# A change to a kernel

A Trainium2 kernel in raw Bass. Each change is traced through the code before it is run; then its result is given, and at the end why.

## The inputs

From the reference program:

~~~python
kernel_name = 'mk_conv_seq_d1_conv_nhwc64_3acdc1'
_drawn_inputs = setup_inputs
def setup_inputs(seed: int = 0):
    np.random.seed(seed)
    _w = jnp.asarray
    def _rec_inputs():
        import jax
        import jax.numpy as jnp
        _gk = jax.random.key(seed)
        x = -0.000125 + 0.9999 * jax.random.normal(jax.random.fold_in(_gk, 1), (8, 128, 512, 64), jnp.float32)
        return x
    x = _rec_inputs()
    def _L0_conv_setup():
        import jax, jax.numpy as jnp
        import numpy as np
        B, C, N, T = (8, 128, 512, 64)
        key = jax.random.key(seed)
        ks = jax.random.split(key, 16)
        s = 0.05
        return {'x': jax.random.normal(ks[0], (B, C, N, T), jnp.float32), 'W_w': jax.random.normal(ks[1], (C, C), jnp.float32) * s, 'W_b': jax.random.normal(ks[2], (C,), jnp.float32) * s, 'conv_w': jax.random.normal(ks[3], (C, C), jnp.float32) * s, 'conv_b': jax.random.normal(ks[4], (C,), jnp.float32) * s, 'theta': jax.random.normal(ks[5], (C, C), jnp.float32) * s, 'memory': jax.random.normal(ks[6], (N, C), jnp.float32) * s, 'a_vec': jax.random.uniform(ks[7], (2 * C, 1), jnp.float32) * s, 'cw': jax.random.normal(ks[8], (N, N), jnp.float32) * s, 'cwa': jax.random.normal(ks[9], (N, N), jnp.float32) * s, 'fc_w': jax.random.normal(ks[10], (1, 2), jnp.float32) * s, 'fc_b': jax.random.normal(ks[11], (1,), jnp.float32) * s, 'emb': jax.random.normal(ks[12], (1, C, N, 1), jnp.float32), 'cheb': jax.random.normal(ks[13], (1, N, N), jnp.float32)}
    _L0_conv_all = _L0_conv_setup()
    _L0_conv_in = {k: v for k, v in _L0_conv_all.items() if k in ('W_w', 'W_b', 'conv_w', 'conv_b', 'theta', 'memory', 'a_vec', 'cw', 'cwa', 'fc_w', 'fc_b', 'emb', 'cheb', )}
    del _L0_conv_all
    return {
        "x": x,
        "L0_conv_W_w": _L0_conv_in["W_w"],
        "L0_conv_W_b": _L0_conv_in["W_b"],
        "L0_conv_conv_w": _L0_conv_in["conv_w"],
        "L0_conv_conv_b": _L0_conv_in["conv_b"],
        "L0_conv_theta": _L0_conv_in["theta"],
        "L0_conv_memory": _L0_conv_in["memory"],
        "L0_conv_a_vec": _L0_conv_in["a_vec"],
        "L0_conv_cw": _L0_conv_in["cw"],
        "L0_conv_cwa": _L0_conv_in["cwa"],
        "L0_conv_fc_w": _L0_conv_in["fc_w"],
        "L0_conv_fc_b": _L0_conv_in["fc_b"],
        "L0_conv_emb": _L0_conv_in["emb"],
        "L0_conv_cheb": _L0_conv_in["cheb"],
    }
def setup_inputs(seed=0):
    import zlib
    import numpy as np
    out = dict(_drawn_inputs(seed))
    spreads = {}
    factors = {'L0_conv_W_w': 7.439,
     'L0_conv_W_b': 4.09,
     'L0_conv_conv_w': 3.678,
     'L0_conv_theta': 3.4,
     'L0_conv_memory': 200.0,
     'L0_conv_a_vec': 8.0,
     'L0_conv_cw': 8.0,
     'L0_conv_cwa': 200.0,
     'L0_conv_fc_w': 200.0,
     'L0_conv_conv_b': 8.0}
    for name, (base, spread) in spreads.items():
        noise = np.random.default_rng([zlib.crc32(name.encode()), seed]).standard_normal(out[name].shape)
        drawn = base * np.exp(spread * noise) if base else spread * noise
        out[name] = jnp.asarray(drawn.astype(out[name].dtype))
    for name, factor in factors.items():
        out[name] = (out[name] * factor).astype(out[name].dtype)
    return out
~~~

## The kernel

This version passes the check below. Parts that the changes do not touch are left out, as marked.

~~~python
from contextlib import ExitStack
import numpy as np
import concourse.bass as bass
from concourse import mybir
F32 = mybir.dt.float32
F32R = mybir.dt.float32r
I32 = mybir.dt.int32
ALU = mybir.AluOpType
ACT = mybir.ActivationFunctionType
AX = mybir.AxisListType
B, C, N, T = 8, 128, 512, 64
P = 128
NT = N // P
KEEP = int(N * 0.8)
SCALE = float(np.float32(1.0) / np.sqrt(np.float32(C)))
BODY = 8
TURNS = T // BODY
LOOP_TURNS = 4
HALF = NT // 2
PAIRS = BODY // 2
POOL_PAIRS = 3
SPAN = PAIRS + POOL_PAIRS
POOL_ADDS = {0: 0, 1: 1, 2: 2, 4: 3, 5: 4, 6: 5}
SEARCHES = 6
BITS = (LOOP_TURNS + 1) * SEARCHES
SLOTS = BITS + SEARCHES
FIRST = BODY - SEARCHES
ENOUGH = 2 * KEEP - 1 - N
ZBUF = 4
BIG = 2.0 * N
CHMIX0, ZSUM0, ZL0, NODE0, SCALED0, ROW0, RELU0, SUMS0 = 2, 2, 1, 4, 2, 2, 1, 1
STEPS = 50
def build(nc, x, w_nat, w_t, w_b, theta_t, conv_t, conv_b, mem_t, a_vec, cw, cwa, fc, emb, bits_f, bits_i, cand0, out):
    with ExitStack() as ctx:
        def sb(name, shape, dt=F32):
            return ctx.enter_context(nc.sbuf_tensor(name, shape, dt))
        def ps(name, shape):
            return ctx.enter_context(nc.psum_tensor(name, shape, F32))
        def sem(name):
            return ctx.enter_context(nc.semaphore(name))
# ... lines 41 to 46 left out
        adj_hi = sb("adj_hi", [P, NT, N], F32R)
        adj_lo = sb("adj_lo", [P, NT, N], F32R)
        prob = sb("prob", [P, NT, N])
        work = sb("work", [P, NT, 2, N])
        cw_sb = sb("cw_sb", [P, NT, N])
        cwa_sb = sb("cwa_sb", [P, NT, N])
        x_hi = sb("x_hi", [P, 2, N], F32R)
        x_lo = sb("x_lo", [P, 2, N], F32R)
        zsum = sb("zsum", [P, NT, P])
        z_hi = sb("z_hi", [P, ZBUF, NT, P], F32R)
        z_lo = sb("z_lo", [P, ZBUF, NT, P], F32R)
        scaled = sb("scaled", [P, 2, N])
        hT = sb("hT", [P, N])
# ... lines 60 to 66 left out
        mixT = sb("mixT", [P, P])
        pT = sb("pT", [P, P])
        p_split = sb("p_split", [P, 2, P], F32R)
        pb_row = sb("pb_row", [P, P])
        wb_sb = sb("wb_sb", [P, 1])
        wb_t = sb("wb_t", [P, 1])
        cb_sb = sb("cb_sb", [P, 1])
# ... lines 74 to 93 left out
        lsum = sb("lsum", [P, NT])
        lrec = sb("lrec", [P, NT])
# ... lines 96 to 98 left out
        ps_mix = [ps(f"ps_mix{i}", [P, 2 * N]) for i in range(2)]
        ps_out = [ps(f"ps_out{i}", [P, N]) for i in range(2)]
# ... lines 101 to 103 left out
        pair_out = [sem(f"pair_out{i}") for i in range(PAIRS)]
        staged_d = [sem(f"staged_d{i}") for i in range(PAIRS)]
        staged_p = [sem(f"staged_p{i}") for i in range(PAIRS)]
        pre = sem("pre")
        pre_sb = sem("pre_sb")
        xh_ready = sem("xh_ready")
        xl_ready = sem("xl_ready")
        chmix_done = sem("chmix_done")
        zpart = sem("zpart")
        zsum_ready = sem("zsum_ready")
        zh_ready = sem("zh_ready")
        zl_ready = sem("zl_ready")
        node_done = sem("node_done")
        scaled_ready = sem("scaled_ready")
        row_done = sem("row_done")
# ... lines 119 to 133 left out
        logit_sum = sem("logit_sum")
        lneg_ready = sem("lneg_ready")
        lexp_done = sem("lexp_done")
        lrec_ready = sem("lrec_ready")
        prob_ready = sem("prob_ready")
        counted = sem("counted")
        missed = sem("missed")
# ... lines 141 to 143 left out
        balanced = sem("balanced")
        masked = sem("masked")
        ahi_ready = sem("ahi_ready")
        alo_dve = sem("alo_dve")
        alo_pool = sem("alo_pool")
        dve_step = sem("dve_step")
        N_CONST = 16 * 15
        MAKE_START = [0, 3, 6, 9]
        MASK_START = [0, 3, BODY, BODY + 3]
        PROJECT_H, PROJECT_WH = BODY + 2, BODY + 4
        def at(start, u, offset):
            return [i for i in range(NT) if start[i] + offset == u]
        def cands(k):
            return k + (1 if isinstance(k, int) and k < SEARCHES else 2)
        block = ctx.enter_context(nc.Block())
        @block.sync
        def _(sp):
            def load_x(g_pair, s):
                sp.dma_start(x_in[:, s, :, :], x_flat[g_pair]).then_inc(pair_in[s], 16)
            x_flat = x.rearrange("b q c k n -> (b q) c k n")
            o_flat = out.rearrange("b q c k n -> (b q) c k n")
            def stream_d(r, turn, s):
                sp.dma_start(stage_d[:, s, :, :], x[r, turn * SPAN + s]).then_inc(staged_d[s], 16)
            def stream_p(r, turn, s):
                sp.dma_start(stage_p[:, s, :, :], x[r, turn * SPAN + (PAIRS + s)]).then_inc(staged_p[s], 16)
            def stream_last(r, s):
                sp.dma_start(stage_p[:, s, :, :], x[r, LOOP_TURNS * SPAN + s]).then_inc(staged_p[s], 16)
            def summed(r, turn, s):
                sp.wait_ge(sums_d, r * (T // 2) + turn * BODY + (2 * s + 2 + SUMS0))
                sp.nop(nofuse=True)
                if s < POOL_PAIRS:
                    sp.wait_ge(sums_p, r * (T // 2) + turn * (2 * POOL_PAIRS) + (2 * s + 2 + SUMS0))
                sp.nop(nofuse=True)
            def next_stream(r, turn, s):
                summed(r, turn, s)
                stream_d(r, turn + 1, s)
                if s < POOL_PAIRS:
                    stream_p(r, turn + 1, s)
            def last_stream(r, s):
                if s < POOL_PAIRS:
                    summed(r, LOOP_TURNS - 1, s)
                stream_last(r, s)
# ... lines 186 to 189 left out
            for dst, src in ((w_sb, w_nat), (wT_sb, w_t), (thT_sb, theta_t), (cvT_sb, conv_t), (memT_sb, mem_t),
                             (emb_sb, emb), (wb_sb, w_b), (cb_sb, conv_b), (a_sb, a_vec), (bitf_sb, bits_f),
                             (biti_sb, bits_i), (cand0_sb, cand0)):
                sp.dma_start(dst[:, :], src).then_inc(consts_in, 16)
            sp.dma_start(fc_sb[:, :], fc.to_broadcast([P, 3])).then_inc(consts_in, 16)
            with sp.Fori(0, LOOP_TURNS - 1) as turn:
                for s in range(PAIRS):
# ... lines 197 to 203 left out
            def move(g_pair, s, last=False):
                sp.wait_ge(row_done, g_pair * 2 + (2 * s + 2 + ROW0))
                sp.dma_start(o_flat[g_pair + s], o_out[:, s, :, :]).then_inc(pair_out[s], 16)
                if not last:
                    load_x(g_pair + (PAIRS + s), s)
            def batch(b, main, sums, last=False):
                g_pair = b * (T // 2)
                r = b + 2
                if sums:
                    sp.wait_ge(sums_d, r * (T // 2) + SUMS0)
                    sp.nop(nofuse=True)
                    sp.wait_ge(sums_p, r * (T // 2) + SUMS0)
                    sp.nop(nofuse=True)
                    for s in range(PAIRS):
                        stream_d(r, 0, s)
                        if s < POOL_PAIRS:
                            stream_p(r, 0, s)
                if main:
                    for k in range(2):
                        for s in range(PAIRS):
                            move(g_pair + k * PAIRS, s)
                if sums or main:
                    with sp.Fori(0, LOOP_TURNS - 1) as turn:
                        for s in range(PAIRS):
                            if main:
                                move(g_pair + turn * PAIRS + 2 * PAIRS, s)
                            if sums:
                                next_stream(r, turn, s)
                for k in (5, 6, 7):
                    for s in range(PAIRS):
                        if main:
                            move(g_pair + k * PAIRS, s, last and k == 7)
                        if sums and k == 5:
                            last_stream(r, s)
# ... lines 238 to 245 left out
        def _(pe):
            pe.sem_inc(chmix_done, CHMIX0)
            pe.sem_inc(node_done, NODE0)
            pe.wait_ge(consts_in, N_CONST)
            nc.tensor.matmul(ps_adj[:, 0, 0:P], thT_sb[:, :], cvT_sb[:, :], start=True, stop=True).then_inc(pre, 1)
            pe.wait_ge(pre_sb, 1)
            nc.tensor.matmul(ps_adj[:, 1, 0:P], w_sb[:, :], mixT[:, :], start=True, stop=True).then_inc(pre, 1)
            pe.wait_ge(pre_sb, 2)
            nc.tensor.matmul(ps_adj[:, 0, 0:P], wb_sb[:, 0:1].to_broadcast([P, P]), mixT[:, :], start=True, stop=True).then_inc(pre, 1)
            pe.wait_ge(pre_sb, 5)
            def project_h(r):
                pe.wait_ge(sums_d, r * (T // 2) + (T // 2 + SUMS0))
                pe.wait_ge(sums_p, r * (T // 2) + (T // 2 + SUMS0))
                pe.wait_ge(relu_done, r * NT + RELU0)
                nc.tensor.matmul(ps_adj[:, 0, :], wT_sb[:, :], xs_d[:, :], start=True, stop=False)
                nc.tensor.matmul(ps_adj[:, 0, :], wT_sb[:, :], xs_p[:, :], start=False, stop=True).then_inc(h_ps, 1)
            def project_wh(r):
                pe.wait_ge(h_sb, r + 1)
                nc.tensor.matmul(ps_adj[:, 1, :], a_sb[:, 1:2].to_broadcast([P, P]), hT[:, :], start=True, stop=True)
                for i in range(NT):
                    last = nc.tensor.matmul(ps_adj[:, 0, i:i + 1], hT[:, i * P:(i + 1) * P], a_sb[:, 0:1], start=True, stop=True)
                last.then_inc(wh_ps, 1)
            def scores(a, i):
                if i == 0:
                    pe.wait_ge(erow_ready, a + 1)
                    pe.wait_ge(wh1_ready, a + 1)
                else:
                    pe.wait_ge(relu_done, a * NT + i + RELU0)
                h_i = hT[:, i * P:(i + 1) * P]
                nc.tensor.matmul(ps_adj[:, 0, :], h_i, memT_sb[:, :], start=True, stop=True)
                nc.tensor.matmul(ps_adj[:, 1, :], h_i, hT[:, :], start=True, stop=True).then_inc(s_done, 1)
            def make(a, u):
                for i in at(MAKE_START, u, 0):
                    scores(a, i)
            def project(r, u):
                if u == PROJECT_H:
                    project_h(r)
                if u == PROJECT_WH:
                    project_wh(r)
            def channel_mix(g, u):
                pe.wait_ge(xl_ready, g + (u + 1))
                pe.wait_ge(zsum_ready, g + (u - 1 + ZSUM0))
                o = ps_mix[u % 2]
                for i in range(NT):
                    c = i * 2 * P
                    nc.tensor.matmul(o[:, c:c + 2 * P], x_hi[:, u % 2, i * P:(i + 1) * P], p_split[:, :, :].rearrange("p s d -> p (s d)"), start=True, stop=False)
                    last = nc.tensor.matmul(o[:, c:c + P], x_lo[:, u % 2, i * P:(i + 1) * P], p_split[:, 0, :], start=False, stop=True)
                last.then_inc(chmix_done, 1)
            def node_mix(b, g, u, first=False):
                pe.wait_ge(zl_ready, g + (u + 1 + ZL0))
                pe.wait_ge(scaled_ready, g + (u - 1 + SCALED0))
                o = ps_out[u % 2][:, :]
                for i in range(NT):
                    if first:
                        if i < NT - 1:
                            pe.wait_ge(alo_dve, b * (NT - 1) + (i + 1))
                        else:
                            pe.wait_ge(alo_pool, b + 1)
                    nc.tensor.matmul(o, z_hi[:, u % ZBUF, i, :], adj_hi[:, i, :], start=i == 0, stop=False)
                    nc.tensor.matmul(o, z_hi[:, u % ZBUF, i, :], adj_lo[:, i, :], start=False, stop=False)
                    last = nc.tensor.matmul(o, z_lo[:, u % ZBUF, i, :], adj_hi[:, i, :], start=False, stop=i == NT - 1)
                last.then_inc(node_done, 1)
            def turn_of(b, g, main, side, k=None, last=False):
                for u in range(BODY):
                    if main and not (last and u >= BODY - 2):
                        channel_mix(g, u + 2)
                    side(u)
                    if main:
                        node_mix(b, g, u, first=k == 0 and u == 0)
            def batch(b, main, adjacency, sums, last=False):
                a, r, g = b + 1, b + 2, b * T
                for k in range(2):
                    turn_of(b, g + k * BODY, main, lambda u: adjacency and make(a, u + k * BODY), k)
                if main:
                    with pe.Fori(0, LOOP_TURNS) as turn:
                        turn_of(b, g + turn * BODY + 2 * BODY, main, lambda u: None)
                for k in range(2):
                    turn_of(b, g + (6 + k) * BODY, main, lambda u: sums and project(r, u + k * BODY), last=last and k == 1)
# ... lines 324 to 333 left out
        def _(act):
            act.wait_ge(pre, 1)
            nc.scalar.copy(mixT[:, :], ps_adj[:, 0, 0:P]).then_inc(pre_sb, 1)
            act.wait_ge(pre, 2)
            nc.scalar.copy(pT[:, :], ps_adj[:, 1, 0:P]).then_inc(pre_sb, 1)
            act.wait_ge(pre_sb, 2)
            nc.scalar.copy(p_split[:, 0, :], pT[:, :]).then_inc(pre_sb, 1)
            nc.scalar.mul(wb_t[:, :], wb_sb[:, :], float(T))
            act.wait_ge(pre, 3)
            nc.scalar.copy(pb_row[:, :], ps_adj[:, 0, 0:P]).then_inc(pre_sb, 1)
            act.sem_inc(relu_done, RELU0)
            act.wait_ge(pre_sb, 5)
            def take_h(r):
                act.wait_ge(h_ps, r + 1)
                nc.scalar.activation(hT[:, :], ps_adj[:, 0, :], ACT.Identity, bias=wb_t[:, 0:1]).then_inc(h_sb, 1)
            def take_e(r):
                act.wait_ge(wh_ps, r + 1)
                nc.scalar.copy(e_row[:, :], ps_adj[:, 1, :]).then_inc(erow_ready, 1)
            def exps(a, i):
                act.wait_ge(smax_ready, a * NT + (i + 1))
                w = work[:, i, :, :]
                nc.scalar.activation(w.rearrange("p s m -> p (s m)"), ps_adj[:, :, :].rearrange("p s m -> p (s m)"), ACT.Relu, scale=SCALE).then_inc(relu_done, 1)
                act.wait_ge(relu_done, a * NT + (i + 1 + RELU0))
                nc.scalar.activation(w[:, 0, :], w[:, 0, :], ACT.Exp, bias=sneg[:, i, 0:1], accum_out=ssum[:, i, 0:1])
                nc.scalar.activation(w[:, 1, :], w[:, 1, :], ACT.Exp, bias=sneg[:, i, 1:2], accum_out=ssum[:, i, 1:2]).then_inc(exp_done, 1)
            def row_exp(a, i):
                act.wait_ge(lneg_ready, a * NT + (i + 1))
                nc.scalar.activation(prob[:, i, :], prob[:, i, :], ACT.Exp, bias=lneg[:, i:i + 1], accum_out=lsum[:, i:i + 1]).then_inc(lexp_done, 1)
            def normalise(a, i):
                act.wait_ge(lrec_ready, a * NT + (i + 1))
                nc.scalar.mul(prob[:, i, :], prob[:, i, :], lrec[:, i:i + 1]).then_inc(prob_ready, 1)
            def make(a, u):
                for i in at(MAKE_START, u, 1):
                    exps(a, i)
                for i in at(MAKE_START, u, 5):
                    row_exp(a, i)
                for i in at(MAKE_START, u, 6):
                    normalise(a, i)
                if u >= BODY + FIRST:
                    search(a, u - BODY - FIRST, range(HALF))
            def search(a, k, tiles):
                act.wait_ge(cand_ready, a * (SLOTS + 2) + cands(k))
                for i in tiles:
                    last = nc.scalar.activation(sign[:, i, :], prob[:, i, :], ACT.Sign, bias=cand[:, i:i + 1].bitcast(F32), accum_out=count[:, i:i + 1])
                last.then_inc(counted, 1)
            def mask(a, r, u, sums):
                for i in at(MASK_START, u, 1):
                    act.wait_ge(kth_ready, a * NT + (i + 1))
                    nc.scalar.activation(sign[:, i, :], prob[:, i, :], ACT.Sign, bias=kth_neg[:, i:i + 1], accum_out=balance[:, i:i + 1]).then_inc(signed, 1)
                    act.wait_ge(signed, a * NT + (i + 1))
                    nc.scalar.activation(work[:, i, 1, :], sign[:, i, :], ACT.Square, accum_out=unequal[:, i:i + 1]).then_inc(balanced, 1)
                if sums and u == PROJECT_H:
                    take_h(r)
                if sums and u == PROJECT_WH:
                    take_e(r)
                if FIRST <= u < BODY:
                    search(a, BITS + u - FIRST, range(HALF, NT))
            def split_adj(b):
                act.wait_ge(node_done, b * T + NODE0)
                for i in range(NT):
                    act.wait_ge(masked, b * NT + (i + 1))
                    nc.scalar.copy(adj_hi[:, i, :], prob[:, i, :]).then_inc(ahi_ready, 1)
            def split_x(g, u, turns):
                if u % 2 == 0:
                    act.wait_ge(pair_in[u // 2 % PAIRS], (turns + u // BODY) * 16 + 16)
                act.wait_ge(chmix_done, g + (u - 1 + CHMIX0))
                nc.scalar.copy(x_hi[:, u % 2, :], x_in[:, u // 2 % PAIRS, u % 2, :]).then_inc(xh_ready, 1)
            def split_z(g, u):
                act.wait_ge(zsum_ready, g + (u + 1 + ZSUM0))
                act.wait_ge(node_done, g + (u + 1 - ZBUF + NODE0))
                nc.scalar.copy(z_hi[:, u % ZBUF, :, :], zsum[:, :, :]).then_inc(zh_ready, 1)
            def turn_of(b, g, turns, main, side, k=None, last=False):
                for u in range(BODY):
                    if main:
                        if not (last and u >= BODY - 1):
                            split_z(g, u + 1)
                        if k == 0 and u == 0:
                            split_adj(b)
                        if not (last and u >= BODY - 3):
                            split_x(g, u + 3, turns)
                    side(u)
            def batch(b, main, adjacency, sums, last=False):
                a, r, g, n = b + 1, b + 2, b * T, b * TURNS
                for k in range(2):
                    turn_of(b, g + k * BODY, n + k, main, lambda u: adjacency and make(a, u + k * BODY), k)
                with act.Fori(0, LOOP_TURNS) as turn:
                    turn_of(b, g + turn * BODY + 2 * BODY, n + turn + 2, main, lambda u: adjacency and u >= FIRST and search(a, turn * SEARCHES + (SEARCHES + u - FIRST), range(NT)))
                for k in range(2):
                    turn_of(b, g + (6 + k) * BODY, n + 6 + k, main, lambda u: adjacency and mask(a, r, u + k * BODY, sums), last=last and k == 1)
            take_h(0)
            take_e(0)
            batch(-1, False, True, True)
            for u in range(2):
                split_x(0, u, 0)
            split_z(0, 0)
            split_x(0, 2, 0)
            with act.Fori(0, B - 2) as b:
                batch(b, True, True, True)
            batch(B - 2, True, True, False)
            batch(B - 1, True, False, False, last=True)
        @block.gpsimd
        def _(pool):
            pool.sem_inc(row_done, ROW0)
# ... lines 437 to 439 left out
            def clear(r):
                if not (isinstance(r, int) and r == 0):
                    pool.wait_ge(h_ps, r)
                    pool.nop(nofuse=True)
                nc.gpsimd.memset(xs_p[:, :], 0.0).then_inc(cleared_p, 1)
            def add(n, slot_half):
                pool.wait_ge(sums_p, n + SUMS0)
                nc.gpsimd.tensor_tensor(xs_p[:, :], xs_p[:, :], stage_p[:, slot_half // 2, slot_half % 2, :], ALU.add).then_inc(sums_p, 1)
            def add_time(r, turn, u):
                if u in POOL_ADDS:
                    j = POOL_ADDS[u]
                    if j == 0:
                        pool.wait_ge(cleared_p, r + 1)
                    if j % 2 == 0:
                        pool.wait_ge(staged_p[j // 2], r * (16 * (LOOP_TURNS + 1)) + turn * 16 + 16)
                    add(r * (T // 2) + turn * (2 * POOL_PAIRS) + j, j)
            def add_last(r, u):
                if u % 2 == 0:
                    fills = LOOP_TURNS + 1 if u // 2 < POOL_PAIRS else 1
                    pool.wait_ge(staged_p[u // 2], r * (16 * fills) + 16 * fills)
                add(r * (T // 2) + (T // 2 - BODY + u), u)
            def make(a, u):
                for i in at(MAKE_START, u, 3):
                    pool.wait_ge(attn_ready, a * NT + (i + 1))
                    w0 = work[:, i, 0, :]
                    nc.gpsimd.tensor_tensor(w0, w0, cwa_sb[:, i, :], ALU.mult).then_inc(weighted, 1)
                    pool.wait_ge(weighted, a * NT + (i + 1))
                    nc.gpsimd.tensor_tensor(prob[:, i, :], prob[:, i, :], w0, ALU.add).then_inc(logit_sum, 1)
            def split_adj(b):
                pool.wait_ge(ahi_ready, b * NT + NT)
                nc.gpsimd.tensor_tensor(adj_lo[:, NT - 1, :], prob[:, NT - 1, :], adj_hi[:, NT - 1, :], ALU.subtract).then_inc(alo_pool, 1)
            def split_x(g, u):
                pool.wait_ge(xh_ready, g + (u + 1))
                nc.gpsimd.tensor_tensor(x_lo[:, u % 2, :], x_in[:, u // 2 % PAIRS, u % 2, :], x_hi[:, u % 2, :], ALU.subtract).then_inc(xl_ready, 1)
            def add_skip(g, u, turns):
                if u % 2 == 0:
                    pool.wait_ge(pair_out[u // 2], turns * 16 + 16)
                pool.wait_ge(scaled_ready, g + (u + 1 + SCALED0))
                nc.gpsimd.tensor_tensor(o_out[:, u // 2, u % 2, :], scaled[:, u % 2, :], x_in[:, u // 2, u % 2, :], ALU.add).then_inc(row_done, 1)
            def turn_of(b, g, turns, main, side, k=None, last=False):
                for u in range(BODY):
                    if main:
                        if k == 0 and u == 0:
                            split_adj(b)
                        if not (last and u >= BODY - 4):
                            split_x(g, u + 4)
                        add_skip(g, u, turns)
                    side(u)
            def batch(b, main, adjacency, sums, last=False):
                a, r, g, n = b + 1, b + 2, b * T, b * TURNS
                if sums:
                    clear(r)
                for k in range(2):
                    turn_of(b, g + k * BODY, n + k, main, lambda u: adjacency and make(a, u + k * BODY), k)
                if main or sums:
                    with pool.Fori(0, LOOP_TURNS) as turn:
                        turn_of(b, g + turn * BODY + 2 * BODY, n + turn + 2, main, lambda u: sums and add_time(r, turn, u))
                for k in range(2):
                    turn_of(b, g + (6 + k) * BODY, n + 6 + k, main, lambda u: sums and k == 0 and add_last(r, u), last=last and k == 1)
# ... lines 499 to 512 left out
        def _(dve):
            V = nc.vector
            dve.sem_inc(zsum_ready, ZSUM0)
            dve.sem_inc(zl_ready, ZL0)
            dve.sem_inc(scaled_ready, SCALED0)
            dve.sem_inc(sums_d, SUMS0)
            V.memset(one[:, :], 1.0).then_inc(dve_step, 1)
            steps = [0]
            def step(instruction):
                steps[0] += 1
                instruction.then_inc(dve_step, 1)
                return steps[0]
            def after(a, n):
                dve.wait_ge(dve_step, a * STEPS + (n + 1))
            def clear(r):
                if not (isinstance(r, int) and r == 0):
                    dve.wait_ge(h_ps, r)
                V.memset(xs_d[:, :], 0.0).then_inc(cleared_d, 1)
            def add_time(r, turn, u):
                if u % 2 == 0:
                    dve.wait_ge(staged_d[u // 2], r * (16 * LOOP_TURNS) + turn * 16 + 16)
                if u == 0:
                    dve.wait_ge(cleared_d, r + 1)
                dve.wait_ge(sums_d, r * (T // 2) + turn * BODY + (u + SUMS0))
                V.tensor_tensor(xs_d[:, :], xs_d[:, :], stage_d[:, u // 2, u % 2, :], ALU.add).then_inc(sums_d, 1)
            def take_wh1(r):
                dve.wait_ge(wh_ps, r + 1)
                V.tensor_copy(wh1[:, :], ps_adj[:, 0, 0:NT]).then_inc(wh1_ready, 1)
            def score_max(a, i):
                dve.wait_ge(s_done, a * NT + (i + 1))
                after(a, step(V.tensor_reduce(smax[:, i, :], ps_adj[:, :, :], AX.X, ALU.max)))
                V.tensor_scalar(sneg[:, i, :], smax[:, i, :], 0.0, -SCALE, ALU.max, ALU.mult).then_inc(smax_ready, 1)
            def attention(a, i, main):
                dve.wait_ge(exp_done, a * NT + (i + 1))
                if i == 0:
                    if main:
                        dve.wait_ge(alo_dve, a * (NT - 1))
                        dve.wait_ge(alo_pool, a)
                    dve.wait_ge(erow_ready, a + 1)
                    dve.wait_ge(wh1_ready, a + 1)
                w0, w1 = work[:, i, 0, :], work[:, i, 1, :]
                n = step(V.reciprocal(coef[:, i, :], ssum[:, i, :]))
                step(V.scalar_tensor_tensor(prob[:, i, :], e_row[:, :], wh1[:, i:i + 1], cw_sb[:, i, :], ALU.add, ALU.mult))
                after(a, n)
                after(a, step(V.tensor_tensor(coef[:, i, :], coef[:, i, :], fc_sb[:, 0:2], ALU.mult)))
                after(a, step(V.tensor_scalar(w1, w1, coef[:, i, 1:2], fc_sb[:, 2:3], ALU.mult, ALU.add)))
                V.scalar_tensor_tensor(w0, w0, coef[:, i, 0:1], w1, ALU.mult, ALU.add).then_inc(attn_ready, 1)
            def row_max(a, i):
                dve.wait_ge(logit_sum, a * NT + (i + 1))
                after(a, step(V.tensor_reduce(lmax[:, i:i + 1], prob[:, i, :], AX.X, ALU.max)))
                V.tensor_scalar(lneg[:, i:i + 1], lmax[:, i:i + 1], -1.0, None, ALU.mult).then_inc(lneg_ready, 1)
            def make(a, u, main):
                for i in at(MAKE_START, u, 0):
                    score_max(a, i)
                for i in at(MAKE_START, u, 2):
                    attention(a, i, main)
                for i in at(MAKE_START, u, 4):
                    row_max(a, i)
                for i in at(MAKE_START, u, 5):
                    dve.wait_ge(lexp_done, a * NT + (i + 1))
                    V.reciprocal(lrec[:, i:i + 1], lsum[:, i:i + 1]).then_inc(lrec_ready, 1)
                if u == BODY + 1:
                    start_search(a, 0)
                if u >= BODY + FIRST:
                    search(a, u - BODY - FIRST, [(0, u - BODY - FIRST)])
                if u == 2 * BODY - 1:
                    start_search(a, 1)
            def start_search(a, half):
                c = slice(half * HALF, half * HALF + HALF)
                dve.wait_ge(prob_ready, a * NT + half * HALF + HALF)
                V.tensor_copy(cand[:, c], cand0_sb[:, c]).then_inc(cand_ready, 1)
            def search(a, k, halves):
                dve.wait_ge(counted, a * SLOTS + k + 1)
                for half, bit in halves:
                    c = slice(half * HALF, half * HALF + HALF)
                    last = V.tensor_scalar(miss[:, c], count[:, c], float(ENOUGH), bitf_sb[:, bass.ds(bit, 1)], ALU.is_lt, ALU.mult)
                last.then_inc(missed, 1)
                dve.wait_ge(missed, a * SLOTS + k + 1)
                for half, bit in halves:
                    c = slice(half * HALF, half * HALF + HALF)
                    last = V.scalar_tensor_tensor(cand[:, c], miss[:, c], biti_sb[:, bass.ds(bit + 1, 1)], cand[:, c], ALU.bitwise_xor, ALU.bitwise_xor)
                last.then_inc(cand_ready, 1)
            def mask(a, r, u, sums):
# ... lines 596 to 600 left out
                for i in at(MASK_START, u, 0):
                    p, w = prob[:, i, :], work[:, i, 0, :]
                    after(a, step(V.scalar_tensor_tensor(w, p, thr[:, i:i + 1], p, ALU.is_lt, ALU.add)))
                    after(a, step(V.tensor_reduce(kth[:, i:i + 1], w, AX.X, ALU.min)))
                    V.tensor_scalar(kth_neg[:, i:i + 1], kth[:, i:i + 1], -1.0, None, ALU.mult).then_inc(kth_ready, 1)
                for i in at(MASK_START, u, 2):
                    w, squares = work[:, i, 0, :], work[:, i, 1, :]
# ... lines 608 to 611 left out
                for i in at(MASK_START, u, 3):
                    p, w = prob[:, i, :], work[:, i, 0, :]
                    after(a, steps[0])
                    after(a, step(V.scalar_tensor_tensor(w, sign[:, i, :], BIG, w, ALU.mult, ALU.add)))
                    V.scalar_tensor_tensor(p, w, ties_neg[:, i:i + 1], p, ALU.is_ge, ALU.mult).then_inc(masked, 1)
                if FIRST <= u < BODY:
                    search(a, BITS + u - FIRST, [(1, BITS - SEARCHES + u - FIRST)])
                if sums and u == PROJECT_WH:
                    take_wh1(r)
            def split_adj(b):
                for i in range(NT - 1):
                    dve.wait_ge(ahi_ready, b * NT + (i + 1))
                    V.tensor_tensor(adj_lo[:, i, :], prob[:, i, :], adj_hi[:, i, :], ALU.subtract).then_inc(alo_dve, 1)
            def sum_z(g, u):
                v = ps_mix[u % 2][:, :].rearrange("p (i s d) -> p i s d", i=NT, s=2)
                dve.wait_ge(chmix_done, g + (u + 1 + CHMIX0))
                dve.wait_ge(zl_ready, g + (u + ZL0))
                V.tensor_tensor(zsum[:, :, :], v[:, :, 1, :], pb_row[:, :].rearrange("p (o d) -> p o d", o=1).to_broadcast([P, NT, P]), ALU.add).then_inc(zpart, 1)
                dve.wait_ge(zpart, g + (u + 1))
                V.tensor_tensor(zsum[:, :, :], v[:, :, 0, :], zsum[:, :, :], ALU.add).then_inc(zsum_ready, 1)
            def split_z(g, u):
                dve.wait_ge(zh_ready, g + (u + 1))
                V.tensor_tensor(z_lo[:, u % ZBUF, :, :], zsum[:, :, :], z_hi[:, u % ZBUF, :, :], ALU.subtract).then_inc(zl_ready, 1)
            def scale_out(g, u):
                dve.wait_ge(node_done, g + (u + 1 + NODE0))
                dve.wait_ge(row_done, g + (u - 1 + ROW0))
                V.scalar_tensor_tensor(scaled[:, u % 2, :], ps_out[u % 2][:, :], cb_sb[:, 0:1], emb_sb[:, :], ALU.add, ALU.mult).then_inc(scaled_ready, 1)
            def turn_of(b, g, main, side, k=None, last=False):
                for u in range(BODY):
                    z = main and not (last and u >= BODY - 2)
                    if main and k == 0 and u == 0:
                        split_adj(b)
                    if z:
                        sum_z(g, u + 2)
                    side(u)
                    if z:
                        split_z(g, u + 2)
                    if main:
                        scale_out(g, u)
            def batch(b, main, adjacency, sums, last=False):
                a, r, g = b + 1, b + 2, b * T
                steps[0] = 0
                if sums:
                    clear(r)
                for k in range(2):
                    turn_of(b, g + k * BODY, main, lambda u: adjacency and make(a, u + k * BODY, main), k)
                with dve.Fori(0, LOOP_TURNS) as turn:
                    def side(u):
                        if sums:
                            add_time(r, turn, u)
                        if adjacency and u >= FIRST:
                            first, second = turn * SEARCHES + (SEARCHES + u - FIRST), turn * SEARCHES + (u - FIRST)
                            search(a, first, [(0, first), (1, second)])
                    turn_of(b, g + turn * BODY + 2 * BODY, main, side)
                for k in range(2):
                    turn_of(b, g + (6 + k) * BODY, main, lambda u: adjacency and mask(a, r, u + k * BODY, sums), last=last and k == 1)
                assert steps[0] == (STEPS if adjacency else 0), steps
            clear(0)
            with dve.Fori(0, LOOP_TURNS) as turn:
                for u in range(BODY):
                    add_time(0, turn, u)
            dve.wait_ge(pre_sb, 4)
            V.tensor_tensor(p_split[:, 1, :], pT[:, :], p_split[:, 0, :], ALU.subtract).then_inc(pre_sb, 1)
            take_wh1(0)
            batch(-1, False, True, True)
            for u in range(2):
                sum_z(0, u)
# ... lines 679 to 683 left out
def kernel(**inputs):
# ... lines 685 to 689 left out
    data = [
# ... lines 691 to 703 left out
        ("bits_f", np.tile(pow2.astype(np.float32), (P, 1))),
        ("bits_i", np.tile(pow2.astype(np.int32), (P, 1))),
# ... lines 706 to 709 left out
    for name, w in data:
        w = np.ascontiguousarray(w)
        arrays[name + "_dram"] = w
        args.append(nc.dram_tensor(name + "_dram", w.shape, mybir.dt.from_np(w.dtype), kind="ExternalInput").ap())
    out = nc.dram_tensor("out_dram", (B, T // 2, C, 2, N), F32, kind="ExternalOutput").ap()
# ... lines 715 to 719 left out
~~~

## The check

Each version is built for the chip and then run in the instruction-level simulator with its race detector on. The run must end, and the outputs must be finite and agree with the reference within bounds. A version can fail by a data race, a semaphore race, a deadlock, NaN or inf, wrong values, a read of memory that it has not written, or a refusal by the build. The simulator fills memory that was never written with NaN and refuses most reads of bytes that still belong to an earlier tile. The race detector takes semaphore waits and drains, with what follows from them, as order. Queue order serves between TensorE's matmuls and transposes, except in the row-tile case below; on another engine it does not order a compute instruction's write after an earlier compute instruction's read, whatever the distance. It also counts as data races, when nothing orders them, two engines on one PSUM bank and 32-partition quadrant, reads included; two matmuls from different row tiles of one tiling mode into one bank and quadrant; and two Pool instructions in which different Q7 cores both read or both write the same 16 partitions, the cores being counted from each operand's start partition. A wait on an engine's compute instruction covers its earlier compute instructions. Most reads of SBUF or PSUM bytes last written under another tensor's name are refused, padding included.

## Change 1, to the kernel above

~~~diff
--- before.py
+++ after.py
@@ -28,8 +28,9 @@
 ENOUGH = 2 * KEEP - 1 - N
 ZBUF = 4
 BIG = 2.0 * N
+Q = 32
 CHMIX0, ZSUM0, ZL0, NODE0, SCALED0, ROW0, RELU0, SUMS0 = 2, 2, 1, 4, 2, 2, 1, 1
-STEPS = 50
+STEPS = 54
 def build(nc, x, w_nat, w_t, w_b, theta_t, conv_t, conv_b, mem_t, a_vec, cw, cwa, fc, emb, bits_f, bits_i, cand0, out):
     with ExitStack() as ctx:
         def sb(name, shape, dt=F32):
@@ -52,6 +53,7 @@
         cwa_sb = sb("cwa_sb", [P, NT, N])
         x_hi = sb("x_hi", [P, 2, N], F32R)
         x_lo = sb("x_lo", [P, 2, N], F32R)
+        zpart = sb("zpart", [P, NT, P])
         zsum = sb("zsum", [P, NT, P])
         z_hi = sb("z_hi", [P, ZBUF, NT, P], F32R)
         z_lo = sb("z_lo", [P, ZBUF, NT, P], F32R)
@@ -67,6 +69,10 @@
         mixT = sb("mixT", [P, P])
         pT = sb("pT", [P, P])
         p_split = sb("p_split", [P, 2, P], F32R)
+        chosen = sb("chosen", [P, 3 * Q])
+        chosen_r = sb("chosen_r", [P, 3 * Q], F32R)
+        pb_parts = sb("pb_parts", [3 * Q, P], F32R)
+        colsum = sb("colsum", [3 * Q, N], F32R)
         pb_row = sb("pb_row", [P, P])
         wb_sb = sb("wb_sb", [P, 1])
         wb_t = sb("wb_t", [P, 1])
@@ -104,12 +110,16 @@
         pair_out = [sem(f"pair_out{i}") for i in range(PAIRS)]
         staged_d = [sem(f"staged_d{i}") for i in range(PAIRS)]
         staged_p = [sem(f"staged_p{i}") for i in range(PAIRS)]
+        chosen_set = sem("chosen_set")
         pre = sem("pre")
         pre_sb = sem("pre_sb")
         xh_ready = sem("xh_ready")
         xl_ready = sem("xl_ready")
         chmix_done = sem("chmix_done")
-        zpart = sem("zpart")
+        part_ready = sem("part_ready")
+        colsum_done = sem("colsum_done")
+        colsum_hi = sem("colsum_hi")
+        colsum_split = sem("colsum_split")
         zsum_ready = sem("zsum_ready")
         zh_ready = sem("zh_ready")
         zl_ready = sem("zl_ready")
@@ -134,7 +144,6 @@
         logit_sum = sem("logit_sum")
         lneg_ready = sem("lneg_ready")
         lexp_done = sem("lexp_done")
-        lrec_ready = sem("lrec_ready")
         prob_ready = sem("prob_ready")
         counted = sem("counted")
         missed = sem("missed")
@@ -148,7 +157,7 @@
         alo_pool = sem("alo_pool")
         dve_step = sem("dve_step")
         N_CONST = 16 * 15
-        MAKE_START = [0, 3, 6, 9]
+        MAKE_START = [0, 2, 5, 8]
         MASK_START = [0, 3, BODY, BODY + 3]
         PROJECT_H, PROJECT_WH = BODY + 2, BODY + 4
         def at(start, u, offset):
@@ -252,7 +261,8 @@
             nc.tensor.matmul(ps_adj[:, 1, 0:P], w_sb[:, :], mixT[:, :], start=True, stop=True).then_inc(pre, 1)
             pe.wait_ge(pre_sb, 2)
             nc.tensor.matmul(ps_adj[:, 0, 0:P], wb_sb[:, 0:1].to_broadcast([P, P]), mixT[:, :], start=True, stop=True).then_inc(pre, 1)
-            pe.wait_ge(pre_sb, 5)
+            pe.wait_ge(pre_sb, 7)
+            pe.wait_ge(chosen_set, 3)
             def project_h(r):
                 pe.wait_ge(sums_d, r * (T // 2) + (T // 2 + SUMS0))
                 pe.wait_ge(sums_p, r * (T // 2) + (T // 2 + SUMS0))
@@ -295,23 +305,38 @@
                 pe.wait_ge(zl_ready, g + (u + 1 + ZL0))
                 pe.wait_ge(scaled_ready, g + (u - 1 + SCALED0))
                 o = ps_out[u % 2][:, :]
+                sums = ps_out[1][0:3 * Q, :]
+                if first:
+                    pe.wait_ge(scaled_ready, g + SCALED0)
                 for i in range(NT):
                     if first:
                         if i < NT - 1:
                             pe.wait_ge(alo_dve, b * (NT - 1) + (i + 1))
                         else:
                             pe.wait_ge(alo_pool, b + 1)
+                        nc.tensor.matmul(sums, chosen_r[:, :], adj_hi[:, i, :], start=i == 0, stop=False)
+                        last = nc.tensor.matmul(sums, chosen_r[:, :], adj_lo[:, i, :], start=False, stop=i == NT - 1)
+                        if i == NT - 1:
+                            last.then_inc(colsum_done, 1)
                     nc.tensor.matmul(o, z_hi[:, u % ZBUF, i, :], adj_hi[:, i, :], start=i == 0, stop=False)
                     nc.tensor.matmul(o, z_hi[:, u % ZBUF, i, :], adj_lo[:, i, :], start=False, stop=False)
-                    last = nc.tensor.matmul(o, z_lo[:, u % ZBUF, i, :], adj_hi[:, i, :], start=False, stop=i == NT - 1)
-                last.then_inc(node_done, 1)
+                    nc.tensor.matmul(o, z_lo[:, u % ZBUF, i, :], adj_hi[:, i, :], start=False, stop=False)
+            def add_bias(b, u, first):
+                if first:
+                    pe.wait_ge(colsum_split, b + 1)
+                nc.tensor.matmul(ps_out[u % 2][:, :], pb_parts[:, :], colsum[:, :], start=False, stop=True).then_inc(node_done, 1)
             def turn_of(b, g, main, side, k=None, last=False):
                 for u in range(BODY):
+                    first = k == 0 and u == 0
+                    if main and first:
+                        node_mix(b, g, u, first=True)
                     if main and not (last and u >= BODY - 2):
                         channel_mix(g, u + 2)
                     side(u)
+                    if main and not first:
+                        node_mix(b, g, u)
                     if main:
-                        node_mix(b, g, u, first=k == 0 and u == 0)
+                        add_bias(b, u, first)
             def batch(b, main, adjacency, sums, last=False):
                 a, r, g = b + 1, b + 2, b * T
                 for k in range(2):
@@ -341,8 +366,10 @@
             nc.scalar.mul(wb_t[:, :], wb_sb[:, :], float(T))
             act.wait_ge(pre, 3)
             nc.scalar.copy(pb_row[:, :], ps_adj[:, 0, 0:P]).then_inc(pre_sb, 1)
+            act.wait_ge(pre_sb, 4)
+            nc.scalar.copy(pb_parts[:, :], pb_row[0:3 * Q, :]).then_inc(pre_sb, 1)
             act.sem_inc(relu_done, RELU0)
-            act.wait_ge(pre_sb, 5)
+            act.wait_ge(pre_sb, 7)
             def take_h(r):
                 act.wait_ge(h_ps, r + 1)
                 nc.scalar.activation(hT[:, :], ps_adj[:, 0, :], ACT.Identity, bias=wb_t[:, 0:1]).then_inc(h_sb, 1)
@@ -359,16 +386,11 @@
             def row_exp(a, i):
                 act.wait_ge(lneg_ready, a * NT + (i + 1))
                 nc.scalar.activation(prob[:, i, :], prob[:, i, :], ACT.Exp, bias=lneg[:, i:i + 1], accum_out=lsum[:, i:i + 1]).then_inc(lexp_done, 1)
-            def normalise(a, i):
-                act.wait_ge(lrec_ready, a * NT + (i + 1))
-                nc.scalar.mul(prob[:, i, :], prob[:, i, :], lrec[:, i:i + 1]).then_inc(prob_ready, 1)
             def make(a, u):
-                for i in at(MAKE_START, u, 1):
+                for i in at(MAKE_START, u, 2):
                     exps(a, i)
-                for i in at(MAKE_START, u, 5):
+                for i in at(MAKE_START, u, 6):
                     row_exp(a, i)
-                for i in at(MAKE_START, u, 6):
-                    normalise(a, i)
                 if u >= BODY + FIRST:
                     search(a, u - BODY - FIRST, range(HALF))
             def search(a, k, tiles):
@@ -382,9 +404,9 @@
                     nc.scalar.activation(sign[:, i, :], prob[:, i, :], ACT.Sign, bias=kth_neg[:, i:i + 1], accum_out=balance[:, i:i + 1]).then_inc(signed, 1)
                     act.wait_ge(signed, a * NT + (i + 1))
                     nc.scalar.activation(work[:, i, 1, :], sign[:, i, :], ACT.Square, accum_out=unequal[:, i:i + 1]).then_inc(balanced, 1)
-                if sums and u == PROJECT_H:
+                if sums and u == PROJECT_H + 1:
                     take_h(r)
-                if sums and u == PROJECT_WH:
+                if sums and u == PROJECT_WH + 1:
                     take_e(r)
                 if FIRST <= u < BODY:
                     search(a, BITS + u - FIRST, range(HALF, NT))
@@ -393,11 +415,18 @@
                 for i in range(NT):
                     act.wait_ge(masked, b * NT + (i + 1))
                     nc.scalar.copy(adj_hi[:, i, :], prob[:, i, :]).then_inc(ahi_ready, 1)
+                act.wait_ge(colsum_done, b + 1)
+                nc.scalar.copy(colsum[:, :], ps_out[1][0:3 * Q, :]).then_inc(colsum_hi, 1)
             def split_x(g, u, turns):
                 if u % 2 == 0:
                     act.wait_ge(pair_in[u // 2 % PAIRS], (turns + u // BODY) * 16 + 16)
                 act.wait_ge(chmix_done, g + (u - 1 + CHMIX0))
                 nc.scalar.copy(x_hi[:, u % 2, :], x_in[:, u // 2 % PAIRS, u % 2, :]).then_inc(xh_ready, 1)
+            def take_part(g, u):
+                v = ps_mix[u % 2][:, :].rearrange("p (i s d) -> p i s d", i=NT, s=2)
+                act.wait_ge(chmix_done, g + (u + 1 + CHMIX0))
+                act.wait_ge(zsum_ready, g + (u + ZSUM0))
+                nc.scalar.copy(zpart[:, :, :], v[:, :, 1, :]).then_inc(part_ready, 1)
             def split_z(g, u):
                 act.wait_ge(zsum_ready, g + (u + 1 + ZSUM0))
                 act.wait_ge(node_done, g + (u + 1 - ZBUF + NODE0))
@@ -412,6 +441,8 @@
                         if not (last and u >= BODY - 3):
                             split_x(g, u + 3, turns)
                     side(u)
+                    if main and not (last and u >= BODY - 2):
+                        take_part(g, u + 2)
             def batch(b, main, adjacency, sums, last=False):
                 a, r, g, n = b + 1, b + 2, b * T, b * TURNS
                 for k in range(2):
@@ -425,8 +456,10 @@
             batch(-1, False, True, True)
             for u in range(2):
                 split_x(0, u, 0)
+            take_part(0, 0)
             split_z(0, 0)
             split_x(0, 2, 0)
+            take_part(0, 1)
             with act.Fori(0, B - 2) as b:
                 batch(b, True, True, True)
             batch(B - 2, True, True, False)
@@ -516,6 +549,11 @@
             dve.sem_inc(zl_ready, ZL0)
             dve.sem_inc(scaled_ready, SCALED0)
             dve.sem_inc(sums_d, SUMS0)
+            V.memset(chosen[:, :], 0.0).then_inc(chosen_set, 1)
+            dve.wait_ge(chosen_set, 1)
+            V.memset(chosen[:, :].rearrange("p (r q) -> p r q", q=Q)[:, :, 0:1], 1.0).then_inc(chosen_set, 1)
+            dve.wait_ge(chosen_set, 2)
+            V.tensor_copy(chosen_r[:, :], chosen[:, :]).then_inc(chosen_set, 1)
             V.memset(one[:, :], 1.0).then_inc(dve_step, 1)
             steps = [0]
             def step(instruction):
@@ -561,16 +599,19 @@
                 dve.wait_ge(logit_sum, a * NT + (i + 1))
                 after(a, step(V.tensor_reduce(lmax[:, i:i + 1], prob[:, i, :], AX.X, ALU.max)))
                 V.tensor_scalar(lneg[:, i:i + 1], lmax[:, i:i + 1], -1.0, None, ALU.mult).then_inc(lneg_ready, 1)
+            def normalise(a, i):
+                dve.wait_ge(lexp_done, a * NT + (i + 1))
+                after(a, step(V.reciprocal(lrec[:, i:i + 1], lsum[:, i:i + 1])))
+                V.tensor_scalar(prob[:, i, :], prob[:, i, :], lrec[:, i:i + 1], None, ALU.mult).then_inc(prob_ready, 1)
             def make(a, u, main):
-                for i in at(MAKE_START, u, 0):
+                for i in at(MAKE_START, u, 1):
                     score_max(a, i)
-                for i in at(MAKE_START, u, 2):
+                for i in at(MAKE_START, u, 3):
                     attention(a, i, main)
-                for i in at(MAKE_START, u, 4):
+                for i in at(MAKE_START, u, 5):
                     row_max(a, i)
-                for i in at(MAKE_START, u, 5):
-                    dve.wait_ge(lexp_done, a * NT + (i + 1))
-                    V.reciprocal(lrec[:, i:i + 1], lsum[:, i:i + 1]).then_inc(lrec_ready, 1)
+                for i in at(MAKE_START, u, 7):
+                    normalise(a, i)
                 if u == BODY + 1:
                     start_search(a, 0)
                 if u >= BODY + FIRST:
@@ -616,19 +657,21 @@
                     V.scalar_tensor_tensor(p, w, ties_neg[:, i:i + 1], p, ALU.is_ge, ALU.mult).then_inc(masked, 1)
                 if FIRST <= u < BODY:
                     search(a, BITS + u - FIRST, [(1, BITS - SEARCHES + u - FIRST)])
-                if sums and u == PROJECT_WH:
+                if sums and u == PROJECT_WH + 1:
                     take_wh1(r)
             def split_adj(b):
                 for i in range(NT - 1):
                     dve.wait_ge(ahi_ready, b * NT + (i + 1))
                     V.tensor_tensor(adj_lo[:, i, :], prob[:, i, :], adj_hi[:, i, :], ALU.subtract).then_inc(alo_dve, 1)
+            def split_colsum(b):
+                dve.wait_ge(colsum_hi, b + 1)
+                low = slice(Q, 2 * Q)
+                V.tensor_tensor(colsum[low, :], ps_out[1][low, :], colsum[low, :], ALU.subtract).then_inc(colsum_split, 1)
             def sum_z(g, u):
                 v = ps_mix[u % 2][:, :].rearrange("p (i s d) -> p i s d", i=NT, s=2)
-                dve.wait_ge(chmix_done, g + (u + 1 + CHMIX0))
+                dve.wait_ge(part_ready, g + (u + 1))
                 dve.wait_ge(zl_ready, g + (u + ZL0))
-                V.tensor_tensor(zsum[:, :, :], v[:, :, 1, :], pb_row[:, :].rearrange("p (o d) -> p o d", o=1).to_broadcast([P, NT, P]), ALU.add).then_inc(zpart, 1)
-                dve.wait_ge(zpart, g + (u + 1))
-                V.tensor_tensor(zsum[:, :, :], v[:, :, 0, :], zsum[:, :, :], ALU.add).then_inc(zsum_ready, 1)
+                V.tensor_tensor(zsum[:, :, :], v[:, :, 0, :], zpart[:, :, :], ALU.add).then_inc(zsum_ready, 1)
             def split_z(g, u):
                 dve.wait_ge(zh_ready, g + (u + 1))
                 V.tensor_tensor(z_lo[:, u % ZBUF, :, :], zsum[:, :, :], z_hi[:, u % ZBUF, :, :], ALU.subtract).then_inc(zl_ready, 1)
@@ -643,6 +686,8 @@
                         split_adj(b)
                     if z:
                         sum_z(g, u + 2)
+                    if main and k == 0 and u == 0:
+                        split_colsum(b)
                     side(u)
                     if z:
                         split_z(g, u + 2)
@@ -670,8 +715,10 @@
             with dve.Fori(0, LOOP_TURNS) as turn:
                 for u in range(BODY):
                     add_time(0, turn, u)
-            dve.wait_ge(pre_sb, 4)
+            dve.wait_ge(pre_sb, 5)
             V.tensor_tensor(p_split[:, 1, :], pT[:, :], p_split[:, 0, :], ALU.subtract).then_inc(pre_sb, 1)
+            low = slice(2 * Q, 3 * Q)
+            V.tensor_tensor(pb_parts[low, :], pb_row[low, :], pb_parts[low, :], ALU.subtract).then_inc(pre_sb, 1)
             take_wh1(0)
             batch(-1, False, True, True)
             for u in range(2):
~~~

### Trace

1. Hunks in order:
- Constants: `Q = 32`; `STEPS` 50 to 54.
- SBUF: `zpart` (2 KiB per partition), `chosen`, `chosen_r`, `pb_parts`, `colsum`. Growth is about 5.3 KiB.
- Semaphores: `chosen_set`, `part_ready`, `colsum_done`, `colsum_hi`, `colsum_split` added; `zpart` and `lrec_ready` removed.
- `MAKE_START` becomes `[0, 2, 5, 8]`.
- PE: waits `pre_sb` 7 and `chosen_set` 3; column sums go into `ps_out[1][0:96]`; `add_bias` closes each group; the first `node_mix` precedes `channel_mix`.
- ACT: `pb_parts` copy, `normalise` removed, offsets 2 and 6, `take_h`/`take_e` one later, `colsum` copy, `take_part`.
- DVE: `chosen` set-up, `normalise`, offsets 1, 3, 5, 7, `take_wh1` one later, `split_colsum`, shorter `sum_z`, `pb_parts` low part.

2. Space: the visible large tensors sum to about 88 KiB; `x_in`, `o_out` and the staging buffers have hidden declarations, so the total cannot be formed. Growth is small. No PSUM is added.

3. `STEPS`: per tile, `score_max` 1, `attention` 4, `row_max` 1, and now `normalise` 1. That is one more for each of four tiles, 50 + 4 = 54. The assert agrees, and `after` uses the same constant.

4. Start-up. `pre_sb`: ACT makes 1, 2, 3, 4 (`pb_row`), then waits for 4 and makes 5 (`pb_parts`). DVE waits for 5, so its 6 and 7 cannot meet any earlier wait. `pb_parts[64:96]` is rewritten from `pb_row[64:96]` by DVE after ACT's copy; both SBUF inputs start in quadrant 2. PE waits for 7. `chosen` is memset, waited on, partly set to one, waited on and copied to `chosen_r`; PE waits for `chosen_set` 3. Each new tensor is written under its own name before its first read.

5. Arithmetic. Formerly z carried pb on every node, so the output gained pb[d] times the column sum of adj over n. `chosen` is one in columns 0, 32 and 64, so `ps_out[1]` rows 0, 32 and 64 hold the column sum S and the other rows hold 0. After the splits, `colsum` rows 0 and 64 are S_hi and row 32 is S minus S_hi. `pb_parts` rows 0 and 32 are pb_hi and row 64 is pb_lo. The product is pb_hi·S_hi + pb_hi·S_lo + pb_lo·S_hi, the same three-term split as the rest. Zero rows add nothing, as `pb_parts` is finite. The bias term is correct.

6. Are the groups safe in PSUM? The first `node_mix` has two groups open, in `ps_out[0]` and `ps_out[1]`, each 512 fp32 and thus one bank. The Trainium skill's PSUM page limits a `first_mm` clear to its own bank, so neither disturbs the other. `add_bias` uses `start=False` on the still-open `ps_out[u % 2]`; between it and the group only `ps_mix` and `ps_adj` are written. Its K is 96 from partition 0, not another row-tile start.

7. Who else touches `ps_out[1]`? The earlier reader is `scale_out` for row g-1; `pe.wait_ge(scaled_ready, g + SCALED0)` covers it. ACT copies after `colsum_done`; DVE reads after `colsum_hi`. Row u=1 writes the bank next: its own `scaled_ready` wait is only g + 2, which does not cover the DVE read. But `add_bias` for u=0 has already waited for `colsum_split` b+1 on the same queue. Closed. For the next batch, ACT's overwrite of `colsum` waits for `colsum_done` b+2, which covers every earlier `add_bias` read.

8. Can the first turn deadlock? PE: column sums and `node_mix` need DVE's and Pool's `split_adj`, which need ACT's `adj_hi` copies. ACT reaches them after `split_z(g, 1)`, whose zsum came from DVE's previous turn. ACT then waits for `colsum_done`, which PE gives without needing later ACT work. ACT copies `colsum`, does `split_x(3)` (needs channel mix 1, done), then `take_part(2)`, which needs `channel_mix(2)`. PE issues that before `add_bias`. DVE takes part 2 in `sum_z`, then `split_colsum`, and PE's `add_bias` proceeds. `scale_out(0)` comes after. No cycle.

9. `take_part` and `sum_z`. For index u, ACT waits `chmix_done` g+u+3 (index u) and `zsum_ready` g+u+2 (index u-1), so the previous read of `zpart` is finished. DVE waits `part_ready` g+u+1. ACT and DVE reads of one `ps_mix` pair are ordered by that. `channel_mix(u+2)` waits `zsum_ready` g+u+3, which is index u, covering both reads. Trips: batch 0 prologue does parts 0 and 1, turn u does u+2, middle u=3 does 5, the last batch stops before u=6, matching DVE's `z`. ACT's prologue order, part 0, `split_z` 0, part 1, suits DVE: sum 1 needs zl 0, which needs zh 0. DVE's and PE's prologue lines are partly left out.

10. Pipeline of make, by turn:
- Tile 0: scores 0, max 1, exps 2, attention 3, Pool 3, row_max 5, row_exp 6, normalise 7.
- Tile 1: 2, 3, 4, 5, 5, 7, 8, 9.
- Tile 2: 5, 6, 7, 8, 8, 10, 11, 12.
- Tile 3: 8, 9, 10, 11, 11, 13, 14, 15.

PE at u=2 waits for tile 0's relu in ACT turn 2; does ACT wait for PE u=2 first? `split_z(3)` needs zsum 3, from part 3 in ACT turn 1 and mix 3 in PE turn 1; `split_x(5)` needs mix 3 too. Both are earlier. DVE's `split_z(u+2)` needs ACT's turn u+1 `split_z`, which precedes ACT's side work. Pool at 3 follows `add_skip(3)`, released by DVE's own turn 3, while `row_max(0)` is at 5. No cycle.

11. `normalise` on DVE. It waits `lexp_done`, and `after` orders the reciprocal before its use as a scalar, the hazard the Trainium skill's VectorE page warns of. `start_search(a, 0)` at u=9 follows normalise(1) in `make` and waits `prob_ready` 2; `start_search(a, 1)` at u=15 follows normalise(3). ACT reads the normalised `prob` only after `cand_ready`. The next batch's `lrec` write is covered by the `prob_ready` waits. No visible wait on `lrec_ready` remains; parts of DVE's mask are left out.

12. Projections: PE at 10, `take_h` at 11, `project_wh` at 12, `take_e` and `take_wh1` at 13 in different banks. `scores(0)` still waits for both, and 13 is below 16. `ps_adj` stays guarded by `relu_done`.

13. Legality: ACT and DVE read PSUM and write SBUF; `split_colsum` has one PSUM input and starts at 32 throughout. `chosen`'s memsets are fp32 with an F32R copy after. Matmul pairs are F32R both sides.

14. No fault survives. The riskiest new access is the DVE read of `ps_out[1]` against row 1's matmuls, closed by `pe.wait_ge(colsum_split, b + 1)`. What remains is the left-out lines and builder rules for the 96-row operands. The forecast is a pass.

Verdict before the run: it passes the check (chance of passing: 83 in 100).

### Result

The version deadlocked.

~~~text
DeadlockException: Deadlock detected!
simulate(): machine quiescent with 18 timeline(s) still parked — deadlock:
  Core 0: PL waits for ACT, ACT waits for PE, PE waits for PL.
  The program has branches, so an instruction said to be still to come may never run.
  Core 0: PL is stuck at I-6412 (TensorTensor, kernel.py:506): xh_ready (Sem120) is 3 and must be >= 4. ACT I-4687 (TensorCopy, kernel.py:424) would add 1, but comes 1 instruction after I-4685, where ACT is stuck; 116 more instructions would add to it.
~~~

## Trying a fix

Pool is stuck in `split_x`: `xh_ready` is 3, and its wait `g + (u + 1)` asks for 4, so row 3 of batch 0, likely from Pool's left-out start-up. ACT supplies rows 0 to 2 first; row 3 is `split_x(g, u + 3, turns)` in turn 0, after `split_adj`. There the new `act.wait_ge(colsum_done, b + 1)` blocks ACT. PE signals it only after tile NT-1, which waits for `alo_pool`, from the Pool `split_adj` queued behind row 3. Step 8 missed that ACT row. Later batches repeat it: Pool's previous u = 7 asks for row 3. A repair must issue row 3 before waiting for `colsum_done`. Moving only the colsum copy suffices: `split_x(3)` needs mix 1, already issued, and Pool's schedule stays.

~~~diff
--- before.py
+++ after.py
@@ -416,4 +416,5 @@
                     act.wait_ge(masked, b * NT + (i + 1))
                     nc.scalar.copy(adj_hi[:, i, :], prob[:, i, :]).then_inc(ahi_ready, 1)
+            def take_colsum(b):
                 act.wait_ge(colsum_done, b + 1)
                 nc.scalar.copy(colsum[:, :], ps_out[1][0:3 * Q, :]).then_inc(colsum_hi, 1)
@@ -441,4 +442,6 @@
                         if not (last and u >= BODY - 3):
                             split_x(g, u + 3, turns)
+                        if k == 0 and u == 0:
+                            take_colsum(b)
                     side(u)
                     if main and not (last and u >= BODY - 2):
~~~

ACT now gives `xh_ready` 4 before it waits for the column sums; Pool then reaches `alo_pool`, PE finishes them, and ACT copies `colsum` before `take_part(2)`. DVE's `sum_z(2)` and `split_colsum` follow in that order. Counts, tensors and reads of `ps_out[1]` stay as they were. The new order adds no visible cycle. The risk is a second fault behind this one: a race, the 96-row operands or a left-out line. Chance of passing: 85 in 100.

The patched version passed the check.

The run confirms that moving the `colsum` copy behind `split_x` removes the deadlock and that no second fault shows in the check; a chip was not tried. The patch cures the order and gives up no part of the change; the copy now only follows row 3's `x_hi`. "Step 8 missed that ACT row" is false: it lists "`split_x(3)`" but misses Pool's need of it. "A repair must issue row 3" first is too strong: by the printed waits, putting Pool's `split_adj` ahead of its row 3 would also open the cycle (not run). For batch 0, "already issued" rests on left-out PE start-up lines. Pool's row 3 of batch 0 is also queued in left-out lines, but the message shows Pool stuck at it, and the printed turns of that batch begin with row 4.

## Why change 1 failed

The deciding rule comes from the code, with in-order queues as the message shows them: a wait also holds back every later increment of its own queue, so it must not stand ahead of one that its answer needs. Before the change ACT's `split_adj` waited only for `node_done` and `masked`, so `x_hi` 3 followed without this need of PE. A chip would hang too (not run): the Trainium skill's page on hangs names unsatisfiable semaphore waits as a cause.

The trace in hindsight. Step 8 went wrong after "Column sums and `node_mix` need DVE's and Pool's `split_adj`, which need ACT's `adj_hi` copies." That sentence is true, but the step took Pool to be already standing at `split_adj` and never asked what Pool queues before it. Its claim that PE gives `colsum_done` "without needing later ACT work" is false, and so is its closing "No cycle."

The printed Pool loop showed this for later batches: `split_x(g, u + 4)` at u=7 of the turn before a batch already handles row 3 of that batch, and `split_adj(b)` comes only in the next turn. ACT's `split_x(g, u + 3, turns)` looks one row less ahead, so it reaches that row only after `split_adj`. The patched version keeps both look-aheads and moves only the wait and the `colsum` copy behind it.

Step 14's "No fault survives." is false as well. Its risk, the PSUM read against row 1, was not where the fault lay.

To carry over. When a change adds a cross-engine wait in the middle of an in-order queue, list what each engine in the chain has queued before the line that should answer, with the look-ahead of each loop (`u + 3` on ACT, `u + 4` on Pool).
